# Two cross-attention layers, with a quantized gated feed-forward and routed experts

A Trainium2 kernel in raw Bass, and a series of changes to it. Each change is traced through the code, then its result is given.

The kernel runs a cross-attention layer with an integer-weight gated feed-forward, then a second cross-attention layer with a top-8 mixture of experts, on 1024 tokens held in `x` as eight tiles of 128. Operands are split into a float32r high part and a low remainder, and PE adds the partial products in eight PSUM banks that the stages share by name. SP loads inputs and weights, copies the later key tiles into `kbd` and stores results, ACT rounds, exponentiates and copies, DVE does maxima, statistics and subtractions, and Pool does low parts, early key tiles and some residual sums. Layer-0 attention advances in ticks of four units per tile, beside the feed-forward steps `s`. Engines are ordered only by counted semaphores, and rings such as the three slots of `kbd` are guarded by counts of finished readers.

## The inputs

The reference program's inputs, by name, type and shape:

~~~text
x: float32 [16, 64, 256]
ctx_512: float32 [16, 64, 64]
g_xattn: float32 [2]
g_ffn: float32 [2]
L0_ffn_wq_gate: int32 [704, 256]
L0_ffn_s_gate: float32 [704]
L0_ffn_wq_up: int32 [704, 256]
L0_ffn_s_up: float32 [704]
L0_ffn_wq_down: int32 [256, 704]
L0_ffn_s_down: float32 [256]
L1_xattn_Wc: float32 [256, 256]
L1_xattn_bc: float32 [256]
L1_ffn_gate_w: float32 [32, 256]
L1_ffn_w_gate_proj: float32 [32, 96, 256]
L1_ffn_w_up_proj: float32 [32, 96, 256]
L1_ffn_w_down_proj: float32 [32, 256, 96]
~~~

## The kernel

This version passes the check below. Parts that the changes do not touch are left out, as marked.

~~~python
from contextlib import ExitStack
import concourse.bass as bass
from concourse import mybir
ALU = mybir.AluOpType
ACT = mybir.ActivationFunctionType
AX = mybir.AxisListType
F32 = mybir.dt.float32
F32R = mybir.dt.float32r
I32 = mybir.dt.int32
P = 128
DM = 256
KC = DM // P
TT = 8
TOK = TT * P
HT = TT // 2
BATCH = 16
SEQ = 64
KEYS = 64
G = 4
BLK = 512
EXPERTS = 32
INNER = 96
TOPK = 8
EPQ = 4
CPQ = EPQ * INNER // P
QUADS = EXPERTS // EPQ
WPACK = 3 * DM
EPS = 1e-5
ZERO_POINT = 128.0
HIDDEN = 704
F0 = (HIDDEN + P - 1) // P
MC = EXPERTS * INNER // P
NEG = -3.0e38
VW = 72
VPAD = 80
RING = 3
WHOLE = 3
SLOTS = 6
WRAW = 3
QP = 4
QT = TT // QP
QTOK = TOK // QP
PASS = tuple((q * F0, (q + 1) * F0) for q in range(QP)) + tuple((QP * F0 + h * MC, QP * F0 + (h + 1) * MC)
                                                              for h in range(2))
MOE0 = QP * F0
STEPS = MOE0 + 2 * MC
LOADS = F0 + 2 * MC
GB, UB, MASK = 0, 1, 7
DB = ((2, 2),) * QP + ((2, 3), (4, 5))
SB, PB, VB, MB = 4, 5, 6, 7
SB2 = 3
BACK = ((2, 3, 2, 3), (2, 3, 6, 0))
TWO = 12
X_TWO = 2
ALONE = 15
BESIDE = {0: (((0, 15),), ((0, 16),)), 1: (((0, 17),), ()), 2: (((0, 18),), ((0, 19),)), 3: (((0, 20),), ()),
# ... lines 57 to 64 left out
START = {14: 0, 27: 1}
ROUTED = (22, 44)
BACK_AT = {7: 0, 13: 1, 19: 2, 25: 3}
PREP = 3
LAG = {"y": (4, 5), "project": (5, 6), "residual": (6, 7), "apply": (7, 8), "turn": (7, 9), "split": (8, 10),
       "logits": (8, 10)}
def due(stage, h, i):
    t, odd = divmod(i - LAG[stage][h], 2)
    return [] if odd or not 0 <= t < HT else [h * HT + t]
def beside(s, place):
    return BESIDE[s][place] if s in BESIDE else ()
def moved(layer, t):
    at = [k for k in range(WHOLE, TT) if k % RING == t % RING]
    if layer == 0:
        return 16 * 16 * (at.index(t) + 1)
    slot = (TT + t) % RING
    below = [k for k in range(WHOLE, TT) if k % RING == slot]
    return 16 * 16 * len(below) + 16 * 8 * (at.index(t) + 1)
def pass_of(s):
    return next(p for p, (a, b) in enumerate(PASS) if a <= s < b)
def first(s):
    return s == PASS[pass_of(s)][0]
def last(s):
    return s + 1 == PASS[pass_of(s)][1]
def tokens(p):
    return slice(p * QTOK, (p + 1) * QTOK) if p < QP else slice((p - QP) * BLK, (p - QP + 1) * BLK)
def tiles(p):
    return range(p * QT, (p + 1) * QT) if p < QP else range((p - QP) * HT, (p - QP + 1) * HT)
def backs(p):
    return p * QT if p < QP else TT + (p - QP) * HT
def width(s):
    return QTOK if s < MOE0 else BLK
def quad(s):
    return (s - PASS[pass_of(s)][0]) // CPQ
class Chain:
    def __init__(self, eng, sem):
        self.eng, self.sem, self.n = eng, sem, 0
    def mark(self, ins):
        ins.then_inc(self.sem, 1)
        self.n += 1
        return self.n
    def wait(self, value=None):
        self.eng.wait_ge(self.sem, self.n if value is None else value)
    def link(self, ins):
        self.mark(ins)
        self.wait()
class Attention:
    def __init__(self, layer, kv_heads, vbd, sb, sem):
# ... lines 113 to 154 left out
        self.chain = sem(n + "chain")
    def tile(self, n):
        return n // self.units
    def values_of(self, pair, b):
        at = (pair * BATCH + b) * VW
        return self.vbd[:, at:at + VW]
    def diagonal(self, half, start, step, n):
        size = BATCH * VW
        return self.vbd[half, start:start + self.npair * (size + step)].rearrange(
            "p (j r) -> p j r", r=size + step)[:, :, 0:size].rearrange("p j (b w) -> p j b w", w=VW)[:, :, :, 0:n]
    def part(self, n):
        u = n % self.units
        return (u // 2, [u % 2]) if self.layer == 0 else (u, [0, 1])
    def doubled(self, n):
        return self.layer == 0 and n < TWO
    def p_before(self, n):
        return n - 2 if self.layer == 0 and n <= TWO else n - 1
    def s_before(self, n):
        return n - 2 if self.layer == 0 else n - 1
    def s_bank(self, n):
        return SB2 if self.layer == 0 and n % 2 else SB
    def p_bank(self, n):
        return GB if self.doubled(n) and n % 2 else PB
    def v_bank(self, q):
        return UB if self.layer == 0 and 2 * q < TWO and q % 2 else VB
    def v_before(self, q):
        return q - 2 if self.layer == 0 and 2 * q <= TWO else q - 1
    def x_bank(self, t):
        if self.layer == 0:
            return DB[0][0] if t < X_TWO else MB
        return MB if t < HT else SB
    def m_bank(self, t):
        if self.layer == 0:
            return MB
        return SB2 if t < HT else PB
# ... lines 190 to 209 left out
class Route:
    def __init__(self, sem):
        self.gw_split = sem("r_gw_split")
        self.logits_done = sem("r_logits_done")
        self.d_ready = sem("r_d_ready")
        self.e_ready = sem("r_e_ready")
        self.w_ready = sem("r_w_ready")
        self.wt_done = sem("r_wt_done")
        self.wt_hi = sem("r_wt_hi")
        self.wt_lo = sem("r_wt_lo")
        self.wt_zero = sem("r_wt_zero")
        self.sel_loaded = sem("r_sel_loaded")
        self.sel_ready = sem("r_sel_ready")
        self.spread_done = sem("r_spread_done")
        self.chain = sem("r_chain")
def build(nc, x_in, ctx_t, ctx_in, g_xattn, g_ffn, w0, s_gate, s_up, s_down, wc_t, bc, gate_t, w1, ident_in,
          kmask0, kmask1, sel_in, out):
    with ExitStack() as stack:
        def sb(name, shape, dt=F32):
            return stack.enter_context(nc.sbuf_tensor(name, shape, dt))
        def sem(name):
            return stack.enter_context(nc.semaphore(name))
        kbd = sb("kbd", [P, RING, 2, 2, 512], F32R)
        vbd0 = sb("vbd0", [P, 4 * BATCH * VW + VPAD])
        vbd1 = sb("vbd1", [P, 2 * BATCH * VW + VPAD])
        A = [Attention(0, 8, vbd0, sb, sem), Attention(1, 4, vbd1, sb, sem)]
        F = Feed(sem)
        R = Route(sem)
        x = sb("x", [P, TT, DM])
        ident = sb("ident", [P, P])
        ctx_k = sb("ctx_k", [P, BATCH, KEYS])
        khl = sb("khl", [P, BATCH, 2, KEYS], F32R)
        kh, kl = khl[:, :, 0], khl[:, :, 1]
        ctx_v = sb("ctx_v", [P, BATCH, 64])
        tg = sb("tg", [P, 4])
        sg = sb("sg", [P, F0])
        su = sb("su", [P, F0])
        sgh = sb("sgh", [P, F0])
        suh = sb("suh", [P, F0])
        sd = sb("sd", [P, KC])
        sdt = sb("sdt", [P, KC])
        wc = sb("wc", [P, KC, DM])
        bcb = sb("bcb", [P, DM])
        gw = sb("gw", [P, KC, EXPERTS])
        gwh = sb("gwh", [P, KC, EXPERTS], F32R)
        gwl = sb("gwl", [P, KC, EXPERTS], F32R)
        neghalf = sb("neghalf", [P, TT])
        one = sb("one", [P, 1])
# ... lines 258 to 280 left out
        xl = sb("xl", [P, KC, TOK], F32R)
        wraw = sb("wraw", [P, WRAW, WPACK])
        wrawi = wraw[:].bitcast(I32)
        wf = sb("wf", [P, 2, WPACK])
        wh = sb("wh", [P, SLOTS, WPACK], F32R)
        wl = sb("wl", [P, SLOTS, WPACK], F32R)
        s_t = sb("s_t", [P, 2, BLK])
        t_t = sb("t_t", [P, 2, BLK])
        h_t = sb("h_t", [P, 2, BLK])
        hh = sb("hh", [P, 2, BLK], F32R)
        hl = sb("hl", [P, 2, BLK], F32R)
        ot = sb("ot", [P, KC, BLK])
        lg = sb("lg", [P, HT, EXPERTS])
        rep = sb("rep", [P, HT, EXPERTS])
        ew = sb("ew", [P, HT, EXPERTS])
        top = sb("top", [P, HT, TOPK])
        esum = sb("esum", [P, HT])
        sel_raw = ot[:].rearrange("p k n -> p (k n)")
        sel = sb("sel", [P, QUADS * P], F32R)
        wts = sb("wts", [P, 2, BLK], F32R)
        bank = [stack.enter_context(nc.psum_tensor(f"bank{i}", [P, 512], F32)) for i in range(8)]
        x_loaded = [sem("x_loaded0"), sem("x_loaded1")]
        k_loaded = [sem("k_loaded0"), sem("k_loaded1")]
        m_loaded = sem("m_loaded")
        v_loaded = sem("v_loaded")
        i_loaded = sem("i_loaded")
        g_loaded = sem("g_loaded")
        w_const = sem("w_const")
        neg_ready = sem("neg_ready")
        tanh_ready = sem("tanh_ready")
        kh_ready = sem("kh_ready")
        kl_ready = sem("kl_ready")
        k_moved = [sem(f"k_moved{i}") for i in range(RING)]
        v_zeroed = [sem("v_zeroed0"), sem("v_zeroed1")]
        k0_ready = sem("k0_ready")
        bcb_ready = sem("bcb_ready")
        scales_ready = sem("scales_ready")
        suh_ready = sem("suh_ready")
        sdt_ready = sem("sdt_ready")
        stored = sem("stored")
        block = stack.enter_context(nc.Block())
        def keys(ops, a, t, r, ready):
            b = slice(2 * t, 2 * t + 2)
            shape = [P, 2, a.hk, KEYS]
            part = khl[:, :, r].bitcast(F32)
            slot = (a.layer * TT + t) % RING
            return ops.tensor_tensor(kbd[:, slot, :, r, 0:a.ns].rearrange("p b (h t) -> p b h t", t=KEYS),
                                     part[:, b, :].unsqueeze(2).to_broadcast(shape),
                                     a.kmask[:].unsqueeze(1).unsqueeze(3).to_broadcast(shape), ALU.mult
                                     ).then_inc(ready, 1)
        def value_ones(eng, ops, a):
            for e in range(2):
                ops.memset(a.diagonal(slice(64 * e, 64 * e + 64), 64 + e, 2, 1), 1.0).then_inc(a.ones_ready, 1)
                eng.wait_ge(a.ones_ready, e + 1)
        @block.sync
        def _(sp):
            x_v = x_in.rearrange("(t p) d -> p t d", p=P)
            out_v = out.rearrange("(t p) d -> p t d", p=P)
            kt = ctx_t.rearrange("p (b t) -> p b t", t=KEYS)
            sp.dma_start(x[:, 0:2, :], x_v[:, 0:2, :]).then_inc(x_loaded[0], 16)
            for half in range(2):
                sp.dma_start(ctx_k[64 * half:64 * half + 64, 0:4], kt[:, 0:4]).then_inc(k_loaded[0], 16)
            sp.dma_start(A[0].kmask[:], kmask0).then_inc(m_loaded, 16)
            sp.dma_start(ident[:], ident_in).then_inc(i_loaded, 16)
            for half in range(2):
                sp.dma_start(ctx_k[64 * half:64 * half + 64, 4:BATCH], kt[:, 4:BATCH]).then_inc(k_loaded[1], 16)
            sp.dma_start(x[:, 2:TT, :], x_v[:, 2:TT, :]).then_inc(x_loaded[1], 16)
            for dst, src in ((tg[:, 0:2], g_xattn), (tg[:, 2:4], g_ffn)):
                sp.dma_start(dst, src.rearrange("(a n) -> a n", a=1).to_broadcast([P, 2])).then_inc(g_loaded, 16)
            for half in range(2):
                sp.dma_start(ctx_v[64 * half:64 * half + 64], ctx_in.rearrange("b t d -> t b d")
                             ).then_inc(v_loaded, 16)
            def move_keys(a, t):
                sp.wait_ge(kh_ready, 2)
                sp.wait_ge(kl_ready, 3)
                sp.wait_ge(a.scored, a.units * (t - RING + 1))
                slot = (a.layer * TT + t) % RING
                for h in range(a.hk):
                    for c in range(2):
                        row = slice(64 * c + h * a.d, 64 * c + (h + 1) * a.d)
                        sp.dma_start(kbd[row, slot, :, :, h * KEYS:(h + 1) * KEYS].rearrange("p b r t -> p (b r) t").bitcast(F32),
                                     khl[row, 2 * t:2 * t + 2].rearrange("p b r t -> p (b r) t").bitcast(F32)
                                     ).then_inc(k_moved[slot], 16)
            def load(i):
                if i >= WRAW:
                    sp.wait_ge(F.wf_ready if i - WRAW < F0 else F.w_split, i - WRAW + 1)
                dst, src = (wrawi, w0[i:i + 1]) if i < F0 else (wraw, w1[(i - F0) % MC:(i - F0) % MC + 1])
                sp.dma_start(dst[:, i % WRAW, :], src.rearrange("a p n -> (a p) n")).then_inc(F.w_loaded[i % WRAW], 16)
            for i in range(2):
                load(i)
            for dst, src in ((sg[:], s_gate), (su[:], s_up), (sd[:], s_down),
                             (wc[:], wc_t.rearrange("(k p) n -> p k n", p=P)),
                             (bcb[:], bc.rearrange("(a n) -> a n", a=1).to_broadcast([P, DM])),
                             (gw[:], gate_t.rearrange("(k p) n -> p k n", p=P)), (A[1].kmask[:], kmask1)):
                sp.dma_start(dst, src).then_inc(w_const, 16)
            sp.dma_start(sel_raw, sel_in).then_inc(R.sel_loaded, 16)
            def store(t0, t1):
                for t in range(t0, t1):
                    sp.wait_ge(F.x_done, TT + t + 1)
                    sp.dma_start(out_v[:, t, :], x[:, t, :]).then_inc(stored, 16)
            for i in range(2, LOADS):
                if i == LOADS - MC + 12:
                    store(0, HT)
                if WHOLE <= i < TT:
                    move_keys(A[0], i)
                if i == F0 + WRAW:
                    for t in range(WHOLE, TT - 1):
                        move_keys(A[1], t)
                if i == 20:
                    move_keys(A[1], TT - 1)
                load(i)
            store(HT, TT)
            sp.wait_ge(stored, 16 * TT)
        @block.gpsimd
        def _(pool):
            ops = nc.gpsimd
            def power(a, t0, t1):
                pool.wait_ge(a.var_ready, t1)
                ops.tensor_scalar(ve[:, t0:t1].unsqueeze(2), mv[:, t0:t1, 1:2], EPS, None, ALU.add
                                  ).then_inc(a.eps_ready, t1 - t0)
                pool.wait_ge(a.eps_ready, t1)
                ops.tensor_tensor(rstd[:, t0:t1], ve[:, t0:t1], neghalf[:, 0:t1 - t0], ALU.pow
                                  ).then_inc(a.pow_ready, t1 - t0)
                pool.wait_ge(a.pow_ready, t1)
                for t in range(t0, t1):
                    ops.tensor_scalar(nmr[:, t:t + 1], mv[:, t, 0:1], rstd[:, t:t + 1], -1.0, ALU.mult, ALU.mult
                                      ).then_inc(a.rstd_ready, 1)
# ... lines 408 to 419 left out
            def q_split(a, t):
                src = xn[:].rearrange("p (g d) -> p g d", g=G)
                pool.wait_ge(a.xn_ready, t + 1)
                if t:
                    pool.wait_ge(a.q_transposed, t)
                elif a.layer == 1:
                    pool.wait_ge(A[0].q_transposed, TT)
                ops.tensor_tensor(qs[:, :, 0, :], src, one[:].unsqueeze(2).to_broadcast([P, G, 64]), ALU.mult
                                  ).then_inc(a.qh_ready, 1)
                pool.wait_ge(a.qh_ready, t + 1)
                ops.tensor_tensor(qs[:, :, 1, :], src, qs[:, :, 0, :].bitcast(F32), ALU.subtract
                                  ).then_inc(a.q_split, 1)
            def key_part(a, t, r):
                if t >= WHOLE:
                    return
                if a.layer == 1 and t == 0 and r == 0:
                    pool.wait_ge(w_const, 16 * 7)
                old = a.layer * TT + t - RING
                if old >= TT:
                    pool.wait_ge(A[1].scored, A[1].units * (old - TT + 1))
                elif old >= 0:
                    pool.wait_ge(A[0].scored, A[0].units * (old + 1))
                keys(ops, a, t, r, a.k_ready)
            def w_low(i):
                src = wf[:, i % 2, :] if i < F0 else wraw[:, i % WRAW, :]
                pool.wait_ge(F.wh_ready, i + 1)
                slot = (i if i < F0 else i - F0) % SLOTS
                ops.tensor_tensor(wl[:, slot, :], src, wh[:, slot, :].bitcast(F32), ALU.subtract
                                  ).then_inc(F.w_split, 1)
            def tick0(n):
                a, (t, u) = A[0], divmod(n, 4)
                if u == 0 and t + 2 < TT:
                    key_part(a, t + 2, 0)
                if n == 3:
                    pool.wait_ge(kh_ready, 2)
                    ops.tensor_tensor(kl[:, 8:BATCH], ctx_k[:, 8:BATCH], kh[:, 8:BATCH].bitcast(F32), ALU.subtract
                                      ).then_inc(kl_ready, 1)
                if u == 1 and t % 2 == 0 and t + 2 < TT:
                    power(a, t + 2, t + 4)
                if u == 1 and t + 2 < TT:
                    key_part(a, t + 2, 1)
                if u == 2 and 0 <= t - 1 < TT:
                    pool.wait_ge(a.y_done, 2 * t)
                    ops.tensor_tensor(x[:, t - 1, :], x[:, t - 1, :], yt[:, (t - 1) % 2, :], ALU.add).then_inc(a.x_done, 1)
                if u == 3 and 0 <= t - 1 < TT:
                    power2(a, t - 1)
                if u == 3 and t + 2 < TT:
# ... lines 467 to 470 left out
                if n == 12:
                    pool.wait_ge(scales_ready, 1)
                    ops.tensor_tensor(suh[:], sgh[:], su[:], ALU.mult).then_inc(suh_ready, 1)
                if n >= 4 and (n - 4) % 3 == 0 and (n - 4) // 3 < F0:
                    w_low((n - 4) // 3)
            def tick1(h, i):
# ... lines 477 to 489 left out
            def tick(k, n):
                tick0(n) if k == 0 else tick1(k - 1, n)
# ... lines 492 to 494 left out
            ops.memset(neghalf[:], -0.5).then_inc(neg_ready, 1)
            pool.wait_ge(kh_ready, 1)
            ops.tensor_tensor(kl[:, 0:4], ctx_k[:, 0:4], kh[:, 0:4].bitcast(F32), ALU.subtract).then_inc(kl_ready, 1)
            pool.wait_ge(neg_ready, 2)
            power(A[0], 0, 2)
            q_split(A[0], 0)
            q_split(A[0], 1)
            pool.wait_ge(kl_ready, 1)
            pool.wait_ge(m_loaded, 16)
            for r in range(2):
                key_part(A[0], 1, r)
            pool.wait_ge(v_zeroed[0], 2)
            value_ones(pool, ops, A[0])
            pool.wait_ge(kh_ready, 2)
            ops.tensor_tensor(kl[:, 4:8], ctx_k[:, 4:8], kh[:, 4:8].bitcast(F32), ALU.subtract).then_inc(kl_ready, 1)
            pool.wait_ge(kl_ready, 2)
            for n in range(ALONE + 1):
                tick0(n)
            for s in range(STEPS):
# ... lines 514 to 517 left out
                m = s - MOE0 + PREP - 1
                if 0 <= m < 2 * MC:
                    pool.wait_ge(F.h_split, s)
                    w_low(F0 + m)
                for k, n in beside(s, 1):
                    tick(k, n + 1)
                if s == 4:
                    ops.memset(wts[:].bitcast(F32), 0.0).then_inc(R.wt_zero, 1)
                if s == 6:
                    ops.memset(vbd1[:], 0.0).then_inc(v_zeroed[1], 1)
                    pool.wait_ge(v_zeroed[1], 1)
                    value_ones(pool, ops, A[1])
                if s + 2 in START:
                    pool.wait_ge(bcb_ready, 1)
                    t = START[s + 2] * HT
                    power(A[1], t, t + 2)
                    q_split(A[1], t)
                if s + 1 in START:
                    t = START[s + 1] * HT
                    power(A[1], t + 2, t + 4)
                    q_split(A[1], t + 1)
        @block.scalar
        def _(act):
            def copy(dst, src, scale=1.0):
                return nc.scalar.activation(dst, src, ACT.Copy, scale=scale)
            def values(a):
                act.wait_ge(v_zeroed[a.layer], 2 - a.layer)
                for e in range(2):
                    half = slice(64 * e, 64 * e + 64)
                    copy(a.diagonal(half, e * a.d, 2 * a.d, a.d),
                         ctx_v[half].rearrange("p b (j r) -> p j b r", r=2 * a.d)[:, :, :, e * a.d:(e + 1) * a.d],
                         tg[half, 0:1] if a.layer == 0 else 1.0).then_inc(a.v_ready, 1)
            def q_copy(a, t):
                act.wait_ge(a.q_transposed, t + 1)
                if t >= 2:
                    act.wait_ge(a.scored, a.units * (t - 1))
                elif a.layer == 1:
                    act.wait_ge(A[0].scored, A[0].total)
                copy(qt[:, t % 2], bank[a.m_bank(t)][:].rearrange("p (g b s) -> p b g s", b=2, s=SEQ)
                     ).then_inc(a.q_ready, 1)
# ... lines 558 to 574 left out
            def scales():
                act.wait_ge(w_const, 16 * 7)
                act.wait_ge(tanh_ready, 1)
                copy(sgh[:], sg[:], 0.5).then_inc(scales_ready, 1)
                copy(sdt[:], sd[:], tg[:, 2:3]).then_inc(sdt_ready, 1)
                copy(bcb[:], bcb[:], tg[:, 1:2]).then_inc(bcb_ready, 1)
            def exp(a, n):
                act.wait_ge(a.sub_done, n + 1)
                if n >= 2:
                    act.wait_ge(a.pt_done, n - 1)
                elif a.layer == 1:
                    act.wait_ge(A[0].pt_done, A[0].total)
                nc.scalar.activation(pt[:, n % 2, :], dt_[:, n % 2, :], ACT.Exp, scale=a.scale).then_inc(a.p_ready, 1)
# ... lines 588 to 596 left out
            def yt_copy(t):
                a = A[1]
                act.wait_ge(a.yt_done, t + 1)
                if t:
                    act.wait_ge(a.proj_done, t)
                copy(yts[:], bank[a.m_bank(t)][:, 0:DM].rearrange("p (k c) -> p k c", c=P)).then_inc(a.yts_ready, 1)
            def x_high(a, t):
                act.wait_ge(a.xt_done, t + 1)
                if a.layer == 1:
                    act.wait_ge(F.u_done, PASS[t // QT][1])
                copy(xh[:, :, t * P:(t + 1) * P], bank[a.x_bank(t)][:, 0:DM].rearrange("p (k c) -> p k c", c=P)
                     ).then_inc(a.xh_ready, 1)
            def w_float(i):
                act.wait_ge(F.w_loaded[i % WRAW], 16 * (i // WRAW + 1))
                if i >= 2:
                    act.wait_ge(F.w_split, i - 1)
                nc.scalar.activation(wf[:, i % 2, :], wrawi[:, i % WRAW, :], ACT.Copy, bias=-ZERO_POINT
                                     ).then_inc(F.wf_ready, 1)
            def w_high(i):
                if i < F0:
                    act.wait_ge(F.wf_ready, i + 1)
                    src, slot = wf[:, i % 2, :], i
                else:
                    act.wait_ge(F.w_loaded[i % WRAW], 16 * (i // WRAW + 1))
                    act.wait_ge(F.dn_done, i + 1)
                    src, slot = wraw[:, i % WRAW, :], (i - F0) % SLOTS
                copy(wh[:, slot, :], src).then_inc(F.wh_ready, 1)
            def tick0(n):
                a, (t, u) = A[0], divmod(n, 4)
# ... lines 626 to 643 left out
                if n == 12:
                    act.wait_ge(R.sel_loaded, 16)
                    copy(sel[:], sel_raw).then_inc(R.sel_ready, 1)
                if n == 27:
                    values(A[1])
# ... lines 649 to 664 left out
            def tick(k, n):
                tick0(n) if k == 0 else tick1(k - 1, n)
            def gate(s):
                c, w = s % F0, width(s)
                act.wait_ge(F.g_done, s + 1)
                if s >= 2:
                    act.wait_ge(F.sg_done, s - 1)
                nc.scalar.activation(s_t[:, s % 2, 0:w], bank[GB][:, 0:w], ACT.Tanh,
                                     scale=sgh[:, c:c + 1] if s < MOE0 else 0.5).then_inc(F.s_ready, 1)
# ... lines 674 to 682 left out
            def take_out(p):
# ... lines 684 to 686 left out
                if p < QP:
                    act.wait_ge(R.sel_ready, 1)
                    act.wait_ge(sdt_ready, 1)
                    for h in range(KC):
                        copy(ot[:, h, 0:QTOK], bank[DB[p][h]][:, h * QTOK:(h + 1) * QTOK], sdt[:, h:h + 1]
                             ).then_inc(F.ot_act, 1)
                else:
                    copy(ot[:, 0, :], bank[DB[p][0]][:], tg[:, 3:4]).then_inc(F.ot_act, 1)
            def route_exp(h):
                act.wait_ge(R.d_ready, h + 1)
                nc.scalar.activation(ew[:], ew[:], ACT.Exp).then_inc(R.e_ready, 1)
            def route_high(h):
                act.wait_ge(R.wt_done, h + 1)
                act.wait_ge(R.wt_zero, 1)
                copy(wts[0:EXPERTS, h, :], bank[PB][0:EXPERTS, :]).then_inc(R.wt_hi, 1)
            act.wait_ge(k_loaded[0], 32)
            copy(kh[:, 0:4], ctx_k[:, 0:4]).then_inc(kh_ready, 1)
            layer_norm(A[0], 0)
            layer_norm(A[0], 1)
            q_copy(A[0], 0)
# ... lines 707 to 712 left out
            act.wait_ge(k_loaded[1], 32)
            copy(kh[:, 4:BATCH], ctx_k[:, 4:BATCH]).then_inc(kh_ready, 1)
            for n in range(1, ALONE + 1):
                tick0(n)
# ... lines 717 to 742 left out
        def _(dve):
            ops = nc.vector
            chains = [Chain(dve, a.chain) for a in A]
            routing = Chain(dve, R.chain)
            def ln_stats(a, t0, t1):
                c = chains[a.layer]
                for t in range(t0, t1):
                    done = c.mark(ops.bn_stats(stats[:, t, :], x[:, t, :]))
                c.wait(done)
                for t in range(t0, t1):
                    ops.bn_aggr(mv[:, t, :], stats[:, t, :]).then_inc(a.var_ready, 1)
            def maximum(a, n):
                dve.wait_ge(a.scored, n + 1)
                s = bank[a.s_bank(n)][:].rearrange("p (h t) -> p h t", t=KEYS)
                return chains[a.layer].mark(ops.reduce_max(mx[:, n % 2, :], s, AX.X))
            def shift(a, n, done):
                chains[a.layer].wait(done)
                if n >= 2:
                    dve.wait_ge(a.p_ready, n - 1)
                elif a.layer == 1:
                    dve.wait_ge(A[0].p_ready, A[0].total)
                ops.tensor_tensor(dt_[:, n % 2, :].rearrange("p (h t) -> p h t", t=KEYS),
                                  bank[a.s_bank(n)][:].rearrange("p (h t) -> p h t", t=KEYS),
                                  mx[:, n % 2, :].unsqueeze(2).to_broadcast([P, 8, KEYS]), ALU.subtract
                                  ).then_inc(a.sub_done, 1)
            def normalise(a, t, b2):
                c, q = chains[a.layer], 2 * t + b2
                dve.wait_ge(a.av_done, a.units // 2 * (q + 1))
                o = bank[a.v_bank(q)][:, 0:2 * P].rearrange("p (i c) -> p i c", c=P)
                rs = rc[:, b2, 0:2 * a.hk].rearrange("p (i h) -> p i h", i=2)
                c.link(ops.reciprocal(rs, o[:, :, 64:64 + a.hk]))
                if b2 == 0 and t >= 2:
                    dve.wait_ge(a.x_done if a.layer == 0 else a.yt_done, t - 1)
                elif b2 == 0 and a.layer == 1:
                    dve.wait_ge(A[0].x_done, TT - 1 + t)
                for g2 in range(2):
                    pi, po = slice(64 * g2, 64 * g2 + 64), slice(64 * b2, 64 * b2 + 64)
                    done = ops.tensor_tensor(
                        yt[po, t % 2].rearrange("p (h i g d) -> p i h g d", h=a.hk, i=2, g=2)[:, :, :, g2, :],
                        o[pi, :, 0:64].rearrange("p i (h d) -> p i h d", d=a.d),
                        rs[pi].unsqueeze(3).to_broadcast([64, 2, a.hk, a.d]), ALU.mult)
                done.then_inc(a.y_done, 1)
            def residual(t):
                a = A[1]
                dve.wait_ge(a.xb_ready, t + 1)
                dve.wait_ge(a.proj_done, t + 1)
                ops.scalar_tensor_tensor(x[:, t, :], bank[a.m_bank(t)][:, 0:DM], tg[:, 1:2], xb[:, t % 2, :],
                                         ALU.mult, ALU.add).then_inc(a.x_done, 1)
            def next_stats(a, t):
# ... lines 792 to 794 left out
                if t:
                    dve.wait_ge(a.rstd2_ready, t)
                elif a.layer == 1:
                    dve.wait_ge(A[0].rstd2_ready, TT)
                ops.bn_aggr(mv2[:], stats2[:]).then_inc(a.var2_ready, 1)
            def x_low(a, t):
                dve.wait_ge(a.xh_ready, t + 1)
                tok = slice(t * P, (t + 1) * P)
                ops.tensor_tensor(xl[:, :, tok], bank[a.x_bank(t)][:, 0:DM].rearrange("p (k c) -> p k c", c=P),
                                  xh[:, :, tok].bitcast(F32), ALU.subtract).then_inc(a.xl_ready, 1)
            def tick0(n):
                a, (t, u) = A[0], divmod(n, 4)
                if n < a.total:
                    done = maximum(a, n)
                if n < TWO:
                    shift(a, n, done)
                if u == 0 and 0 <= t - 1 < TT:
                    normalise(a, t - 1, 0)
                if u == 1 and t % 2 == 0 and t + 2 < TT:
                    if t == 0:
                        dve.wait_ge(x_loaded[1], 16)
                    ln_stats(a, t + 2, t + 4)
                if u == 2 and 0 <= t - 1 < TT:
                    normalise(a, t - 1, 1)
                if u == 2 and 0 <= t - 2 < TT:
                    x_low(a, t - 2)
                if u == 3 and 0 <= t - 1 < TT:
                    next_stats(a, t - 1)
# ... lines 823 to 842 left out
            def tick(k, n):
                tick0(n) if k == 0 else tick1(k - 1, n)
            def gate(s):
                k, w = s % 2, width(s)
                dve.wait_ge(F.s_ready, s + 1)
                ops.scalar_tensor_tensor(t_t[:, k, 0:w], s_t[:, k, 0:w], 1.0, bank[GB][:, 0:w], ALU.add, ALU.mult
                                         ).then_inc(F.sg_done, 1)
# ... lines 850 to 860 left out
            def weigh(s):
                k = s % 2
                dve.wait_ge(F.m_done, s + 1)
                dve.wait_ge(R.spread_done, (pass_of(s) - QP) * QUADS + quad(s) + 1)
                ops.tensor_tensor(h_t[:, k, :], bank[MASK][:], t_t[:, k, :], ALU.mult).then_inc(F.h_full, 1)
            def split_h(s):
                k, w = s % 2, width(s)
                dve.wait_ge(F.hh_ready, s + 1)
                ops.tensor_tensor(hl[:, k, 0:w], h_t[:, k, 0:w], hh[:, k, 0:w].bitcast(F32), ALU.subtract
                                  ).then_inc(F.h_split, 1)
            def take_out(p):
                dve.wait_ge(F.dn_done, PASS[p][1])
                dve.wait_ge(F.back_done, backs(p))
                ops.tensor_scalar(ot[:, 1, :], bank[DB[p][1]][:], tg[:, 3:4], None, ALU.mult).then_inc(F.ot_dve, 1)
            def add_quarter(p):
                t0, t1 = p * QT, (p + 1) * QT
                dve.wait_ge(F.back_done, t1)
                ops.tensor_tensor(x[:, t0:t1, :], bank[DB[p][0]][:].rearrange("p (t d) -> p t d", d=DM),
                                  x[:, t0:t1, :], ALU.add).then_inc(F.x_done, QT)
            def add_tile(p, t):
                tile = tiles(p)[t]
                dve.wait_ge(F.back_done, backs(p) + t + 1)
                ops.tensor_tensor(x[:, tile, :], bank[BACK[p - QP][t]][:, 0:DM], x[:, tile, :], ALU.add).then_inc(F.x_done, 1)
            def route(h):
                dve.wait_ge(R.logits_done, h + 1)
# ... lines 886 to 898 left out
            def route_norm(h):
                dve.wait_ge(R.e_ready, h + 1)
                routing.link(ops.tensor_tensor(ew[:], ew[:], rep[:], ALU.mult))
                routing.link(ops.reduce_sum(esum[:], ew[:], AX.X))
                routing.link(ops.reciprocal(esum[:], esum[:]))
                ops.scalar_tensor_tensor(ew[:], ew[:], 0.5, esum[:].unsqueeze(2).to_broadcast([P, HT, EXPERTS]),
                                         ALU.mult, ALU.mult).then_inc(R.w_ready, 1)
            def route_low(h):
                dve.wait_ge(R.wt_hi, h + 1)
                ops.tensor_tensor(wts[EXPERTS:2 * EXPERTS, h, :], bank[PB][0:EXPERTS, :],
                                  wts[0:EXPERTS, h, :].bitcast(F32), ALU.subtract).then_inc(R.wt_lo, 1)
            ops.memset(vbd0[:, 0:4 * BATCH * VW // 2], 0.0).then_inc(v_zeroed[0], 1)
            dve.wait_ge(x_loaded[0], 16)
            ln_stats(A[0], 0, 2)
            dve.wait_ge(m_loaded, 16)
            dve.wait_ge(kh_ready, 1)
            keys(ops, A[0], 0, 0, k0_ready)
            dve.wait_ge(kl_ready, 1)
            keys(ops, A[0], 0, 1, k0_ready)
            for n in range(ALONE + 1):
# ... lines 919 to 952 left out
        def _(pe):
# ... lines 954 to 964 left out
                    done = nc.tensor.transpose(bank[a.m_bank(t)][:, g * P:(g + 1) * P],
                                               qs[:, g, :, :].rearrange("p r d -> p (r d)").bitcast(F32), ident[:])
                done.then_inc(a.q_transposed, 1)
            def scores(a, n):
                t = a.tile(n)
                if n % a.units == 0:
                    if t >= WHOLE:
                        pe.wait_ge(k_moved[(a.layer * TT + t) % RING], moved(a.layer, t))
                    elif a.layer == 0:
                        pe.wait_ge(a.k_ready if t else k0_ready, 2 * t if t else 2)
                    else:
                        pe.wait_ge(a.k_ready, 2 * (t + 1))
                    pe.wait_ge(a.q_ready, t + 1)
                if a.s_before(n) >= 0:
                    pe.wait_ge(a.sub_done, a.s_before(n) + 1)
                elif a.layer == 1:
                    pe.wait_ge(A[0].sub_done, A[0].total)
                b2, gps = a.part(n)
                slot = (a.layer * TT + t) % RING
                for i, gp in enumerate(gps):
                    for r in range(2):
                        done = nc.tensor.matmul(bank[a.s_bank(n)][:, i * a.ns:(i + 1) * a.ns],
                                                qt[:, t % 2, b2, 2 * gp:2 * gp + 2, :].rearrange("p g s -> p (g s)"),
                                                kbd[:, slot, b2, r, 0:a.ns], start=(r == 0), stop=(r == 1))
                done.then_inc(a.scored, 1)
            def p_transposes(a, n):
                pe.wait_ge(a.p_ready, n + 1)
                if a.p_before(n) >= 0:
                    pe.wait_ge(a.pts_ready, 2 * (a.p_before(n) + 1))
                elif a.layer == 1:
                    pe.wait_ge(A[0].pts_ready, 2 * A[0].total)
                if a.layer == 1 and n >= 2 * HT:
                    t, u = divmod(n, 2)
                    if u == 0 and t + 1 < TT:
                        pe.wait_ge(a.q_ready, t + 2)
                    if u == 0 and t - 3 >= HT:
                        pe.wait_ge(a.x_done, t - 2)
                    if u == 1 and t - 2 >= HT:
                        pe.wait_ge(a.yts_ready, t - 1)
                for j in range(4):
                    done = nc.tensor.transpose(bank[a.p_bank(n)][:, j * P:(j + 1) * P],
                                               pt[:, n % 2, j * P:(j + 1) * P], ident[:])
                done.then_inc(a.pt_done, 1)
            def values(a, n):
                b2, gps = a.part(n)
                t = a.tile(n)
# ... lines 1011 to 1112 left out
            def tick(k, n):
                tick0(n) if k == 0 else tick1(k - 1, n)
            def product(o, w_sl, slot, rh, rl, first, stop, reopened=False):
                nc.tensor.matmul(o, wh[:, slot, w_sl], rh, start=first, stop=False, skip_group_check=reopened)
                nc.tensor.matmul(o, wh[:, slot, w_sl], rl, start=False, stop=False, skip_group_check=reopened)
                return nc.tensor.matmul(o, wl[:, slot, w_sl], rh, start=False, stop=stop, skip_group_check=reopened)
            def slot_of(s):
                return (s % F0 if s < MOE0 else s - MOE0) % SLOTS
            def gate(s):
# ... lines 1122 to 1124 left out
                elif s >= MOE0:
                    pe.wait_ge(F.w_split, s - MOE0 + F0 + 1)
                if first(s):
                    pe.wait_ge(A[p // QP].xl_ready, (p + 1) * QT if p < QP else (p - QP + 1) * HT)
# ... lines 1129 to 1165 left out
            def back_quarter(p):
                pe.wait_ge(F.ot_act, KC * (p + 1))
                for t in range(QT):
                    for h in range(KC):
                        done = nc.tensor.transpose(bank[DB[p][0]][:, t * DM + h * P:t * DM + (h + 1) * P],
                                                   ot[:, h, t * P:(t + 1) * P], ident[:])
                done.then_inc(F.back_done, QT)
            def back_tile(p, t):
# ... lines 1174 to 1177 left out
                for h in range(KC):
                    done = nc.tensor.transpose(bank[BACK[p - QP][t]][:, h * P:(h + 1) * P], ot[:, h, t * P:(t + 1) * P],
                                               ident[:])
                done.then_inc(F.back_done, 1)
            def route_transposes(h):
                pe.wait_ge(R.w_ready, h + 1)
                for t in range(HT):
                    done = nc.tensor.transpose(bank[PB][0:EXPERTS, t * P:(t + 1) * P], ew[:, t, :], ident[:])
                done.then_inc(R.wt_done, 1)
            def spread(s):
                h = pass_of(s) - QP
                if quad(s) == 0:
                    pe.wait_ge(R.sel_ready, 1)
                    pe.wait_ge(R.wt_lo, h + 1)
                if s > MOE0:
                    pe.wait_ge(F.h_full, s - MOE0)
                nc.tensor.matmul(bank[MASK][:], sel[:, quad(s) * P:(quad(s) + 1) * P], wts[:, h, :], start=True,
                                 stop=True).then_inc(R.spread_done, 1)
            pe.wait_ge(i_loaded, 16)
            q_transposes(A[0], 0)
# ... lines 1198 to 1222 left out
def kernel(x, ctx_512, g_xattn, g_ffn, L0_ffn_wq_gate, L0_ffn_s_gate, L0_ffn_wq_up, L0_ffn_s_up, L0_ffn_wq_down,
# ... lines 1224 to 1229 left out
    A = np.asarray
    def halves(rows, n):
        return rows.reshape(n, P, KC, P).transpose(0, 3, 2, 1).reshape(n, P, DM)
    def own_rows(heads):
        return np.tile(np.repeat(np.eye(heads, dtype=np.float32), 64 // heads, axis=0), (2, 1))
# ... lines 1235 to 1241 left out
    def rows(w):
        return w.reshape(EXPERTS // EPQ, EPQ, CPQ, 32, DM).transpose(0, 2, 1, 3, 4).reshape(MC * P, DM)
    w1 = np.concatenate([halves(rows(A(L1_ffn_w_gate_proj)), MC), halves(rows(A(L1_ffn_w_up_proj)), MC),
                         rows(A(L1_ffn_w_down_proj).transpose(0, 2, 1)).reshape(MC, P, DM)], 2)
    ctx = A(ctx_512)
    ins = {
        "x_in": A(x).reshape(TOK, DM),
        "ctx_t": ctx.transpose(2, 0, 1).reshape(64, BATCH * KEYS),
        "ctx_in": ctx,
        "g_xattn": A(g_xattn),
# ... lines 1252 to 1257 left out
        "bc": A(L1_xattn_bc),
        "gate_t": A(L1_ffn_gate_w).T,
        "w1": w1,
        "ident_in": np.eye(P, dtype=np.float32),
        "kmask0": own_rows(8),
        "kmask1": own_rows(4),
        "sel_in": np.pad(np.tile(np.repeat(np.eye(EXPERTS, dtype=np.float32), 32, axis=1), (2, 1)),
                         ((0, P - 2 * EXPERTS), (0, 0))),
    }
    nc = bacc.Bacc("TRN2", target_bir_lowering=False, num_devices=1)
    arrays, args = {}, []
    for name, a in ins.items():
        a = np.ascontiguousarray(a)
        arrays[name] = a
        args.append(nc.dram_tensor(name, a.shape, mb.dt.from_np(a.dtype), kind="ExternalInput").ap())
    args.append(nc.dram_tensor("out", (TOK, DM), F32, kind="ExternalOutput").ap())
    build(nc, *args)
    r = run(nc, [arrays], core_ids=[0])
    return r.results[0]["out"].reshape(BATCH, SEQ, DM)
~~~

## The check

Each version is built for the chip and then run in the instruction-level simulator with its race detector on. The run must end, and the outputs must be finite and agree with the reference within bounds. A version can fail by a data race (a PSUM bank conflict among them), a semaphore race, a deadlock, NaN or inf, wrong values, a read of memory that it has not written, or a refusal by the build. The simulator fills memory that was never written with NaN and refuses most reads of bytes that still belong to an earlier tile.

## Change 1, to the kernel above

~~~diff
--- before.py
+++ after.py
@@ -34,7 +34,6 @@
 VW = 72
 VPAD = 80
 RING = 3
-WHOLE = 3
 SLOTS = 6
 WRAW = 3
 QP = 4
@@ -73,13 +72,6 @@
     return [] if odd or not 0 <= t < HT else [h * HT + t]
 def beside(s, place):
     return BESIDE[s][place] if s in BESIDE else ()
-def moved(layer, t):
-    at = [k for k in range(WHOLE, TT) if k % RING == t % RING]
-    if layer == 0:
-        return 16 * 16 * (at.index(t) + 1)
-    slot = (TT + t) % RING
-    below = [k for k in range(WHOLE, TT) if k % RING == slot]
-    return 16 * 16 * len(below) + 16 * 8 * (at.index(t) + 1)
 def pass_of(s):
     return next(p for p, (a, b) in enumerate(PASS) if a <= s < b)
 def first(s):
@@ -238,8 +230,8 @@
         x = sb("x", [P, TT, DM])
         ident = sb("ident", [P, P])
         ctx_k = sb("ctx_k", [P, BATCH, KEYS])
-        khl = sb("khl", [P, BATCH, 2, KEYS], F32R)
-        kh, kl = khl[:, :, 0], khl[:, :, 1]
+        kh = sb("kh", [P, BATCH, KEYS], F32R)
+        kl = sb("kl", [P, BATCH, KEYS])
         ctx_v = sb("ctx_v", [P, BATCH, 64])
         tg = sb("tg", [P, 4])
         sg = sb("sg", [P, F0])
@@ -310,7 +302,6 @@
         tanh_ready = sem("tanh_ready")
         kh_ready = sem("kh_ready")
         kl_ready = sem("kl_ready")
-        k_moved = [sem(f"k_moved{i}") for i in range(RING)]
         v_zeroed = [sem("v_zeroed0"), sem("v_zeroed1")]
         k0_ready = sem("k0_ready")
         bcb_ready = sem("bcb_ready")
@@ -322,9 +313,9 @@
         def keys(ops, a, t, r, ready):
             b = slice(2 * t, 2 * t + 2)
             shape = [P, 2, a.hk, KEYS]
-            part = khl[:, :, r].bitcast(F32)
+            part = kh[:].bitcast(F32) if r == 0 else kl[:]
             slot = (a.layer * TT + t) % RING
-            return ops.tensor_tensor(kbd[:, slot, :, r, 0:a.ns].rearrange("p b (h t) -> p b h t", t=KEYS),
+            return ops.tensor_tensor(kbd[:, slot, r, :, 0:a.ns].rearrange("p b (h t) -> p b h t", t=KEYS),
                                      part[:, b, :].unsqueeze(2).to_broadcast(shape),
                                      a.kmask[:].unsqueeze(1).unsqueeze(3).to_broadcast(shape), ALU.mult
                                      ).then_inc(ready, 1)
@@ -350,17 +341,6 @@
             for half in range(2):
                 sp.dma_start(ctx_v[64 * half:64 * half + 64], ctx_in.rearrange("b t d -> t b d")
                              ).then_inc(v_loaded, 16)
-            def move_keys(a, t):
-                sp.wait_ge(kh_ready, 2)
-                sp.wait_ge(kl_ready, 3)
-                sp.wait_ge(a.scored, a.units * (t - RING + 1))
-                slot = (a.layer * TT + t) % RING
-                for h in range(a.hk):
-                    for c in range(2):
-                        row = slice(64 * c + h * a.d, 64 * c + (h + 1) * a.d)
-                        sp.dma_start(kbd[row, slot, :, :, h * KEYS:(h + 1) * KEYS].rearrange("p b r t -> p (b r) t").bitcast(F32),
-                                     khl[row, 2 * t:2 * t + 2].rearrange("p b r t -> p (b r) t").bitcast(F32)
-                                     ).then_inc(k_moved[slot], 16)
             def load(i):
                 if i >= WRAW:
                     sp.wait_ge(F.wf_ready if i - WRAW < F0 else F.w_split, i - WRAW + 1)
@@ -381,13 +361,6 @@
             for i in range(2, LOADS):
                 if i == LOADS - MC + 12:
                     store(0, HT)
-                if WHOLE <= i < TT:
-                    move_keys(A[0], i)
-                if i == F0 + WRAW:
-                    for t in range(WHOLE, TT - 1):
-                        move_keys(A[1], t)
-                if i == 20:
-                    move_keys(A[1], TT - 1)
                 load(i)
             store(HT, TT)
             sp.wait_ge(stored, 16 * TT)
@@ -430,8 +403,6 @@
                 ops.tensor_tensor(qs[:, :, 1, :], src, qs[:, :, 0, :].bitcast(F32), ALU.subtract
                                   ).then_inc(a.q_split, 1)
             def key_part(a, t, r):
-                if t >= WHOLE:
-                    return
                 if a.layer == 1 and t == 0 and r == 0:
                     pool.wait_ge(w_const, 16 * 7)
                 old = a.layer * TT + t - RING
@@ -457,6 +428,8 @@
                 if u == 1 and t % 2 == 0 and t + 2 < TT:
                     power(a, t + 2, t + 4)
                 if u == 1 and t + 2 < TT:
+                    if n == 9:
+                        pool.wait_ge(kl_ready, 3)
                     key_part(a, t + 2, 1)
                 if u == 2 and 0 <= t - 1 < TT:
                     pool.wait_ge(a.y_done, 2 * t)
@@ -968,9 +941,7 @@
             def scores(a, n):
                 t = a.tile(n)
                 if n % a.units == 0:
-                    if t >= WHOLE:
-                        pe.wait_ge(k_moved[(a.layer * TT + t) % RING], moved(a.layer, t))
-                    elif a.layer == 0:
+                    if a.layer == 0:
                         pe.wait_ge(a.k_ready if t else k0_ready, 2 * t if t else 2)
                     else:
                         pe.wait_ge(a.k_ready, 2 * (t + 1))
@@ -985,7 +956,7 @@
                     for r in range(2):
                         done = nc.tensor.matmul(bank[a.s_bank(n)][:, i * a.ns:(i + 1) * a.ns],
                                                 qt[:, t % 2, b2, 2 * gp:2 * gp + 2, :].rearrange("p g s -> p (g s)"),
-                                                kbd[:, slot, b2, r, 0:a.ns], start=(r == 0), stop=(r == 1))
+                                                kbd[:, slot, r, b2, 0:a.ns], start=(r == 0), stop=(r == 1))
                 done.then_inc(a.scored, 1)
             def p_transposes(a, n):
                 pe.wait_ge(a.p_ready, n + 1)
@@ -1188,6 +1159,7 @@
                 h = pass_of(s) - QP
                 if quad(s) == 0:
                     pe.wait_ge(R.sel_ready, 1)
+                    pe.wait_ge(R.wt_zero, 1)
                     pe.wait_ge(R.wt_lo, h + 1)
                 if s > MOE0:
                     pe.wait_ge(F.h_full, s - MOE0)
~~~

The change drops the DMA copies of keys into `kbd`, builds tiles 3 to 7 with `key_part` as well, splits `khl` into `kh` and `kl`, swaps two `kbd` axes and adds a `wt_zero` wait in `spread`. Two things are to be checked: whether each `key_part` reads only `kh` and `kl` columns already written, and whether `a.k_ready` and `a.scored` guard every reuse of a `kbd` slot.

ACT fills `kh` columns 0:4 and then 4:16, raising `kh_ready` to 1 and 2. Pool fills `kl` columns 0:4, 4:8 and 8:16, raising `kl_ready` to 1, 2 and 3. `key_part` reads columns 2t and 2t+1. Tile 0 of layer 0, which DVE builds with `keys`, and tile 1 read `kl` after `kl_ready` 1. Tiles 2 and 3 (columns 4 to 7) follow Pool's waits for `kh_ready` 2 and `kl_ready` 2. Tile 4 reads `kl` at tick 9, behind the new wait for 3, which Pool's own tick 3 raises; tiles 5 to 7 come later in Pool's order. A layer-1 call waits for at least 24 layer-0 scores, or for layer-1 scores that follow them, and tile 5 among the 24 was built at tick 13, past that wait. Every column read is written.

Before it reuses a slot, `key_part` waits until tile `old`, three earlier, has all its units in `scored`: 4 per tile in layer 0, 2 in layer 1. `scores` waits for two increments per tile: `k0_ready` 2, then `2 * t`, or `2 * (t + 1)` in layer 1. `keys` and `scores` now both index slot, part, batch. The `wt_zero` wait repeats one that `route_high` makes upstream of `wt_lo`. Reuse is guarded on both sides.

Verdict: it passes the check.

Result: the version passed the check.

## Change 2, on top of change 1

~~~diff
--- before.py
+++ after.py
@@ -209,7 +209,6 @@
         self.wt_done = sem("r_wt_done")
         self.wt_hi = sem("r_wt_hi")
         self.wt_lo = sem("r_wt_lo")
-        self.wt_zero = sem("r_wt_zero")
         self.sel_loaded = sem("r_sel_loaded")
         self.sel_ready = sem("r_sel_ready")
         self.spread_done = sem("r_spread_done")
@@ -287,9 +286,9 @@
         ew = sb("ew", [P, HT, EXPERTS])
         top = sb("top", [P, HT, TOPK])
         esum = sb("esum", [P, HT])
-        sel_raw = ot[:].rearrange("p k n -> p (k n)")
-        sel = sb("sel", [P, QUADS * P], F32R)
-        wts = sb("wts", [P, 2, BLK], F32R)
+        sel_raw = ot[0:2 * EXPERTS].rearrange("p k n -> p (k n)")
+        sel = sb("sel", [2 * EXPERTS, QUADS * P], F32R)
+        wts = sb("wts", [2 * EXPERTS, 2, BLK], F32R)
         bank = [stack.enter_context(nc.psum_tensor(f"bank{i}", [P, 512], F32)) for i in range(8)]
         x_loaded = [sem("x_loaded0"), sem("x_loaded1")]
         k_loaded = [sem("k_loaded0"), sem("k_loaded1")]
@@ -425,9 +424,8 @@
                     pool.wait_ge(kh_ready, 2)
                     ops.tensor_tensor(kl[:, 8:BATCH], ctx_k[:, 8:BATCH], kh[:, 8:BATCH].bitcast(F32), ALU.subtract
                                       ).then_inc(kl_ready, 1)
-                if u == 1 and t % 2 == 0 and t + 2 < TT:
-                    power(a, t + 2, t + 4)
                 if u == 1 and t + 2 < TT:
+                    power(a, t + 2, t + 3)
                     if n == 9:
                         pool.wait_ge(kl_ready, 3)
                     key_part(a, t + 2, 1)
@@ -494,8 +492,6 @@
                     w_low(F0 + m)
                 for k, n in beside(s, 1):
                     tick(k, n + 1)
-                if s == 4:
-                    ops.memset(wts[:].bitcast(F32), 0.0).then_inc(R.wt_zero, 1)
                 if s == 6:
                     ops.memset(vbd1[:], 0.0).then_inc(v_zeroed[1], 1)
                     pool.wait_ge(v_zeroed[1], 1)
@@ -670,7 +666,6 @@
                 nc.scalar.activation(ew[:], ew[:], ACT.Exp).then_inc(R.e_ready, 1)
             def route_high(h):
                 act.wait_ge(R.wt_done, h + 1)
-                act.wait_ge(R.wt_zero, 1)
                 copy(wts[0:EXPERTS, h, :], bank[PB][0:EXPERTS, :]).then_inc(R.wt_hi, 1)
             act.wait_ge(k_loaded[0], 32)
             copy(kh[:, 0:4], ctx_k[:, 0:4]).then_inc(kh_ready, 1)
@@ -783,10 +778,10 @@
                     shift(a, n, done)
                 if u == 0 and 0 <= t - 1 < TT:
                     normalise(a, t - 1, 0)
-                if u == 1 and t % 2 == 0 and t + 2 < TT:
+                if u == 1 and t + 2 < TT:
                     if t == 0:
                         dve.wait_ge(x_loaded[1], 16)
-                    ln_stats(a, t + 2, t + 4)
+                    ln_stats(a, t + 2, t + 3)
                 if u == 2 and 0 <= t - 1 < TT:
                     normalise(a, t - 1, 1)
                 if u == 2 and 0 <= t - 2 < TT:
@@ -1159,7 +1154,6 @@
                 h = pass_of(s) - QP
                 if quad(s) == 0:
                     pe.wait_ge(R.sel_ready, 1)
-                    pe.wait_ge(R.wt_zero, 1)
                     pe.wait_ge(R.wt_lo, h + 1)
                 if s > MOE0:
                     pe.wait_ge(F.h_full, s - MOE0)
@@ -1233,8 +1227,7 @@
         "ident_in": np.eye(P, dtype=np.float32),
         "kmask0": own_rows(8),
         "kmask1": own_rows(4),
-        "sel_in": np.pad(np.tile(np.repeat(np.eye(EXPERTS, dtype=np.float32), 32, axis=1), (2, 1)),
-                         ((0, P - 2 * EXPERTS), (0, 0))),
+        "sel_in": np.tile(np.repeat(np.eye(EXPERTS, dtype=np.float32), 32, axis=1), (2, 1)),
     }
     nc = bacc.Bacc("TRN2", target_bir_lowering=False, num_devices=1)
     arrays, args = {}, []
~~~

The change cuts `sel`, `wts` and `sel_in` to 64 partitions, removes the zeroing of `wts` with its semaphore, and runs the ticks' layer-0 `ln_stats` and `power` one tile at a time. Two things are to be checked: whether `route_high` and `route_low` write every row of `wts` that `spread` reads, and whether the counts on `var_ready`, `eps_ready` and `pow_ready` match the single-tile calls.

`EXPERTS` is 32, so `wts` has 64 rows. `route_high(h)` fills all 512 columns of `wts[0:EXPERTS, h, :]` and raises `wt_hi`. `route_low(h)` waits for `R.wt_hi` at h + 1, writes rows 32 to 63 of the same h and raises `wt_lo`. `spread` waits for `R.wt_lo` at h + 1 before its first matmul on `wts[:, h, :]`, so all 64 rows it reads are written. The dropped rows met zeros from `np.pad` and added nothing to the product. `sel_in`, `sel_raw` and `sel` agree at 64 rows of 1024 columns.

The first calls cover tiles 0 and 1 and leave `var_ready`, `eps_ready` and `pow_ready` at 2. At tick 4t + 1 DVE's `ln_stats(a, t + 2, t + 3)` brings `var_ready` to t + 3, and Pool's `power(a, t + 2, t + 3)` waits for t + 3 at that same tick. It then adds `t1 - t0`, which is 1, to `eps_ready` and `pow_ready` and waits for t + 3 on each. Tile 7 at tick 21 ends at 8. The single `x_loaded[1]` wait covers tiles 2 to 7, so every count meets its wait.

Verdict: it passes the check.

Result: the version passed the check.

## Change 3, to the kernel above

~~~diff
--- before.py
+++ after.py
@@ -985,7 +985,7 @@
                     for r in range(2):
                         done = nc.tensor.matmul(bank[a.s_bank(n)][:, i * a.ns:(i + 1) * a.ns],
                                                 qt[:, t % 2, b2, 2 * gp:2 * gp + 2, :].rearrange("p g s -> p (g s)"),
-                                                kbd[:, slot, b2, r, 0:a.ns], start=(r == 0), stop=(r == 1))
+                                                kbd[:, slot, r, b2, 0:a.ns], start=(r == 0), stop=(r == 1))
                 done.then_inc(a.scored, 1)
             def p_transposes(a, n):
                 pe.wait_ge(a.p_ready, n + 1)
@@ -1188,6 +1188,7 @@
                 h = pass_of(s) - QP
                 if quad(s) == 0:
                     pe.wait_ge(R.sel_ready, 1)
+                    pe.wait_ge(R.wt_zero, 1)
                     pe.wait_ge(R.wt_lo, h + 1)
                 if s > MOE0:
                     pe.wait_ge(F.h_full, s - MOE0)
~~~

The change swaps the two middle indices with which `scores` reads `kbd` and adds a wait on `R.wt_zero` in `spread`. Two things are to be checked: whether `R.wt_zero` is raised on Pool without depending on the `spread` that waits for it, and whether `kbd[:, slot, r, b2, ...]` names the block that `keys` and `move_keys` wrote for that batch and that high or low part.

Pool's memset of `wts` at `s == 4` raises `R.wt_zero`. `spread` also waits for `R.wt_lo`, which `route_low` raises after `R.wt_hi`, which `route_high` raises after its own `act.wait_ge(R.wt_zero, 1)`. The new wait is therefore implied by one that `spread` already makes, and it adds no dependency.

`kbd` is `[P, RING, 2, 2, 512]`. `keys` writes `kbd[:, slot, :, r, 0:a.ns]`, with the batch first and the part second, and `move_keys` writes `kbd[row, slot, :, :, ...]` as `p b r t`, the same order. `scores` now reads `[r, b2]`. Both axes have length 2, so shapes agree and nothing is refused.

For `b2` = 0, the r = 0 matmul reads block [0, 0], the high part of batch 0, but r = 1 reads [1, 0], the high part of batch 1. The bank holds q·(kh0 + kh1). For `b2` = 1 the blocks are [0, 1] and [1, 1], the low remainders of both batches, so the sum is nearly zero. Even batches mix two key sets and odd batches lose their keys. The attention weights are finite and wrong, and so is the output.

Verdict: it gives wrong values.

Result: the version gave wrong values.

~~~text
output 0 (16, 64, 256): relative error 1.825e-01 (under 2e-2 is asked for); farthest at (11, 57, 109): 3.6914916038513184 for -4.311108112335205
~~~

## Change 4, to the kernel above

~~~diff
--- before.py
+++ after.py
@@ -810,10 +810,10 @@
                     shift(a, n, done)
                 if u == 0 and 0 <= t - 1 < TT:
                     normalise(a, t - 1, 0)
-                if u == 1 and t % 2 == 0 and t + 2 < TT:
+                if u == 1 and t + 2 < TT:
                     if t == 0:
                         dve.wait_ge(x_loaded[1], 16)
-                    ln_stats(a, t + 2, t + 4)
+                    ln_stats(a, t + 2, t + 3)
                 if u == 2 and 0 <= t - 1 < TT:
                     normalise(a, t - 1, 1)
                 if u == 2 and 0 <= t - 2 < TT:
@@ -968,9 +968,7 @@
             def scores(a, n):
                 t = a.tile(n)
                 if n % a.units == 0:
-                    if t >= WHOLE:
-                        pe.wait_ge(k_moved[(a.layer * TT + t) % RING], moved(a.layer, t))
-                    elif a.layer == 0:
+                    if a.layer == 0:
                         pe.wait_ge(a.k_ready if t else k0_ready, 2 * t if t else 2)
                     else:
                         pe.wait_ge(a.k_ready, 2 * (t + 1))
~~~

The change makes layer-0 `ln_stats` in the Vector `tick0` run one tile per call, and makes `scores` wait on `a.k_ready` instead of `k_moved` for later tiles. Two things are to be checked: whether the two-tile `power` on Pool can get its `var_ready` count without a circular wait, and whether `a.k_ready` reaches `2 * t` for tiles that `move_keys` fills.

Each `bn_aggr` adds one to `var_ready`. The first call on DVE gives 2, then ticks 1, 5 and 9 bring 3, 4 and 5, and the sixth belongs to tick 13. Pool still runs `power(a, t + 2, t + 4)` at even t, so its tick 9 executes `pool.wait_ge(a.var_ready, t1)` with t1 = 6 against 5. Pool stays there until DVE reaches tick 13, and its own tick 10, with the `x_done` increment for tile 1, waits behind. DVE's tick 11 runs `next_stats(a, 1)`, whose opening lines are left out; it takes the statistics of tile 1 after that sum, so DVE holds at tick 11 and the two engines wait for each other.

Even beyond that, DVE's `tick0(12)` opens with `maximum(a, 12)`, which waits for `scored` 13. Unit 12 is the first of tile 3, and `scores` now waits for `a.k_ready` at `2 * t` = 6. `key_part` returns for t >= `WHOLE`, which is 3, so tiles 1 and 2 give 4. `move_keys` raises `k_moved` instead.

PE holds at 4 of 6 and `scored` stays at 12. DVE, held at tick 11, could not pass tick 12 either, so `var_ready` stays at 5 and Pool holds at tick 9. SP's `move_keys(A[0], 6)` waits for `scored` 16. Pool's later layer-0 `key_part` calls would return without an increment, so nothing releases PE, and the run is deadlocked.

Verdict: it deadlocks.

Result: the version deadlocked.

~~~text
DeadlockException: Deadlock detected!
simulate(): machine quiescent with 6 timeline(s) still parked — deadlock:
  Core 0: PL waits for DVE, DVE waits for PL.
  Core 0: PL is stuck at I-413 (EventSemaphore, just before kernel.py:399): a0_var_ready (Sem105) is 5 and must be >= 6. DVE I-2150 (BNStatsAggregate, kernel.py:753) would add 1, but comes 12 instructions after I-2131, where DVE is stuck; 2 more instructions would add to it.
  Core 0: DVE is stuck at I-2131 (BNStats, kernel.py:794): a0_x_done (Sem120) is 1 and must be >= 2. PL I-421 (TensorTensor, kernel.py:463) would add 1, but comes 6 instructions after I-413, where PL is stuck; 6 more instructions would add to it.
[cut]
~~~
